# A change to a kernel

A Trainium2 kernel in raw Bass. Each change is traced through the code before it is run; then its result is given, and at the end why.

## The inputs

From the reference program:

~~~python
kernel_name = 'mk_prb_d1_jaxref_r8_9cd6d6'
~~~

The reference program's inputs, by name, type and shape:

~~~text
L0_attn_x: float32 [32, 256, 128]
L0_attn_W_x: float32 [256, 128]
L0_attn_b_x: float32 [256]
L0_attn_W_g: float32 [256, 128]
L0_attn_b_g: float32 [256]
L0_attn_conv_w: float32 [256, 1, 3]
L0_attn_conv_b: float32 [256]
L0_attn_A_raw: float32 [256, 16]
L0_attn_B_ssm: float32 [256, 16]
L0_attn_C_ssm: float32 [256, 16]
L0_attn_W_dt: float32 [256, 128]
L0_attn_b_dt: float32 [256]
L0_attn_W_out: float32 [128, 256]
L0_attn_b_out: float32 [128]
L0_attn_ln_g: float32 [128]
L0_attn_ln_b: float32 [128]
L0_ffn_W1: float32 [8, 128, 512]
L0_ffn_b1: float32 [8, 512]
L0_ffn_W2: float32 [8, 512, 128]
L0_ffn_b2: float32 [8, 128]
~~~

## The kernel

This version passes the check below. Parts that the changes do not touch are left out, as marked.

~~~python
from contextlib import ExitStack
import concourse.bass as bass
from concourse import mybir
ALU = mybir.AluOpType
ACT = mybir.ActivationFunctionType
AX_X = mybir.AxisListType.X
F32 = mybir.dt.float32
F32R = mybir.dt.float32r
BF16 = mybir.dt.bfloat16
I32 = mybir.dt.int32
U32 = mybir.dt.uint32
P = 128
Q = 32
NQ = P // Q
FT = 256
EPS = 1e-5
SOFT = 20.0
DT_MIN, DT_MAX = 0.001, 2.0
ROUND = 12582912.0
def ssm_moe_layer(nc, x, W_x, b_x, W_g, b_g, conv_w, conv_b, A_raw, B_ssm, C_ssm, W_dt, b_dt,
                  W_out, b_out, ln_g, ln_b, W1, b1, W2, b2, out):
    B, L, D = x.shape
    H, S = A_raw.shape
    E, _, DFF = W1.shape
    assert D == P and H % P == 0 and DFF % P == 0 and L % P == 0
    NTOK = B * L
    NT = NTOK // P
    HB = H // P
    KB = DFF // P
    NC = L // Q
    BC = B * NC
    CH = 512
    NCH = NTOK // CH
    TPC = CH // P
    NG = P // NQ
# ... lines 36 to 42 stand in the diff
    XT8 = NT // 8
    GB = 4
    NGATE = B // GB
    FH = FT // P
# ... lines 47 to 53 stand in the diff
        def sem(name):
# ... lines 55 to 61 stand in the diff
        RC = sb("RC", [P, HB, NTOK])
        XN = RA[:, :].rearrange("p (t d) -> p t d", d=D)
# ... lines 64 to 68 left out
        READ = RB[:, 1, NGRP * NQ * S:NGRP * NQ * S + NPAIR * P].rearrange("p (r m) -> p r m", m=P)
        RR = sb("RR", [P, 7 * CH], F32R)
        NSLOT = 4
# ... lines 72 to 78 stand in the diff
        W1h = [RR[:, o * DFF:(o + 1) * DFF] for o in (0, 1, 4)]
        W1l = [RR[:, o * DFF:(o + 1) * DFF] for o in (2, 3, 5)]
        XT = sb("XT", [P, 2 * FT], F32R)
        XTX = sb("XTX", [P, 4 * FT])
# ... lines 83 to 90 stand in the diff
        eb = [AR[:, (4 + s) * CH:(5 + s) * CH] for s in range(2)]
        junk = AR[:, 6 * CH:7 * CH]
        W2S = [AR[:, s * DFF:(s + 1) * DFF].rearrange("p (k d) -> p k d", k=KB) for s in range(3)]
# ... lines 94 to 100 left out
        YSB = AR[:, 8 * CH:9 * CH]
# ... lines 102 to 104 left out
        VC = sb("VC", [P, 8 + E * KB])
        bx, bg, bdt, cb = (VC[:, 2 * n:2 * n + 2] for n in range(4))
        B1C = VC[:, 8:8 + E * KB].rearrange("p (e k) -> p e k", e=E)
        cw = sb("cw", [P, HB, 3])
        cwn = sb("cwn", [P, HB, 3])
        cbn = sb("cbn", [P, HB])
        WoT = sb("WoT", [P, HB, D])
        b2s = sb("b2s", [P, 3, D])
        b2p = sb("b2p", [P, D])
# ... lines 114 to 120 left out
        Araw = sb("Araw", [P, HB, S])
# ... lines 122 to 125 left out
        sv = sb("sv", [P, HB, S])
        sv2 = sb("sv2", [P, HB, S])
        acc1 = sb("acc1", [P, HB, NCH])
        acc2 = sb("acc2", [P, HB, NCH])
        sumx = sb("sumx", [P, NCH])
        sumt = sb("sumt", [P, 1])
        dtv = sb("dtv", [P, HB, 2])
# ... lines 133 to 136 left out
        tsi = sb("tsi", [P, E], I32)
        consts = sb("consts", [P, 4])
        epst, softc, c15, rnd = (consts[:, n:n + 1] for n in range(4))
# ... lines 140 to 161 left out
        WT = carve(RC1, 3 * HB * P)
        WOP = carve(RC1, HB * P).rearrange("p (b h) -> p b h", b=HB)
        ST = carve(RC1, NT * 6).rearrange("p (t k) -> p t k", k=6)
        lt = [carve(RC1, NT) for _ in range(12)]
        xd = carve(RC1, 2 * NT).rearrange("p (t k) -> p t k", k=2)
        ti = carve(RC1, NT, I32)
        OH = carve(RC1, E * NT // 2, BF16)
        PI = carve(RC1, E * NT)
        PA = carve(RC1, E * NT)
        ONE = carve(RC1, E * NT)
        NUL = carve(RC1, P // 2, BF16)
        ONEB = carve(RC1, P // 2, BF16)
        e9 = carve(RC1, E + 1)
        ts9 = carve(RC1, E + 1)
# ... lines 176 to 198 left out
        PS = ctx.enter_context(nc.psum_tensor("PS", [P, 8, 512], F32))
        ps = [PS[:, n, :] for n in range(8)]
# ... lines 201 to 206 left out
        s_small = sem("small_loaded")
# ... lines 208 to 219 left out
        s_step = sem("pool_steps")
        s_step2 = sem("sync_steps")
# ... lines 222 to 230 left out
        s_wh = sem("weights_high_ready")
        s_wl = sem("weights_low_ready")
        s_vt = sem("vectors_transposed")
        s_vc = sem("vectors_ready")
# ... lines 235 to 238 left out
        s_wr = sem("weights_copied")
        s_rkd = sem("ranks_read")
        s_oh = sem("one_hot_ready")
        s_rank = sem("ranks_ready")
        s_bnd = sem("group_bounds_ready")
        s_pos = sem("positions_ready")
# ... lines 245 to 247 left out
        s_need = sem("blocks_needed_ready")
        s_needr = sem("blocks_needed_in_a_row")
        s_xt = [sem(f"chunk_transposed_{s}") for s in range(2)]
        s_hi = [sem(f"chunk_high_ready_{s}") for s in range(2)]
        s_lo = [sem(f"chunk_low_ready_{s}") for s in range(2)]
        s_pr = [[sem(f"projected_{n}_{hb}") for hb in range(HB)] for n in ("dt", "u", "g")]
        s_min = [sem(f"clamped_ready_{hb}") for hb in range(HB)]
# ... lines 255 to 257 left out
        s_ue = [sem(f"u_stored_{hb}") for hb in range(HB)]
        s_ge = [sem(f"z_stored_{hb}") for hb in range(HB)]
        s_exp = [sem(f"exp_ready_{hb}") for hb in range(HB)]
        s_ln = [sem(f"softplus_summed_{hb}") for hb in range(HB)]
        s_sig = sem("gate_piece_ready")
        s_asp = sem("a_softplus_input")
        s_asq = sem("a_softplus_done")
        s_earg = sem("exponents_ready")
# ... lines 266 to 274 stand in the diff
        s_b2 = sem("b2_pair_ready")
        s_xs = sem("sorted_tile_loaded")
        s_tt = sem("sorted_tile_transposed")
# ... lines 278 to 280 left out
        s_re = [sem(f"expert_{n}_relu") for n in "ab"]
        s_m2 = sem("expert_output_summed")
        s_ysb = sem("expert_output_in_sbuf")
        s_yad = sem("expert_bias_added")
        s_yst = sem("expert_output_stored")
# ... lines 286 to 304 left out
        ys_v = ys_dram.rearrange("(t h p) d -> t p h d", h=FH, p=P)
# ... lines 306 to 311 left out
        small = [(vrows[0:2, :], b_x.rearrange("(b p) -> b p", p=P)), (vrows[2:4, :], b_g.rearrange("(b p) -> b p", p=P)),
                 (vrows[4:6, :], b_dt.rearrange("(b p) -> b p", p=P)), (vrows[6:8, :], conv_b.rearrange("(b p) -> b p", p=P)),
                 (vrows[8:8 + E * KB, :], b1.rearrange("e (k p) -> (e k) p", p=P)),
                 (cw[:, :, :], conv_w.rearrange("(b p) o k -> p b (o k)", p=P)),
                 (Araw[:, :, :], A_raw.rearrange("(b p) s -> p b s", p=P)),
                 (Bssm[:, :, :], B_ssm.rearrange("(b p) s -> p b s", p=P)),
# ... lines 318 to 323 stand in the diff
            return bass.ds((i & 1) * FT, FT)
        def tile_of(region, i):
# ... lines 326 to 334 stand in the diff
            sp.sem_inc(s_yst, 32)
            for q in range(8):
                sp.dma_start(XN[:, q * XT8:(q + 1) * XT8, :], x_v[:, q * XT8:(q + 1) * XT8, :]).then_inc(s_x[q], 16)
            for dst, src in small:
                sp.dma_start(dst, src, allow_slow_non_contiguous=True).then_inc(s_small, 16)
            sp.wait_ge(s_zero, 1)
            for n in range(NZ):
                w = min(ZR, XSR - n * ZR) * D
                sp.dma_start(xs_z[:, n * ZR * D:n * ZR * D + w], ZERO[:, 0:w]).then_inc(s_fill, 16)
            for n in range(NY):
# ... lines 345 to 351 stand in the diff
            sp.wait_ge(s_nra, QT)
            def store_xn(c):
                if c >= 2:
                    sp.wait_ge(s_xt[c % 2], c // 2)
                sp.dma_start(xn_v[:, c * TPC:(c + 1) * TPC, :], XN[:, c * TPC:(c + 1) * TPC, :]).then_inc(s_xnd, 16)
            def load_w1(k):
# ... lines 358 to 369 stand in the diff
            def wait_rows(i):
                sp.wait_ge(s_ready, sp.value_load(needr[0:1, i], min_val=1, max_val=NT))
            def load_tile(t):
                for q in range(NQ):
                    part = xs_v[q][t] if isinstance(t, int) else xs_v[q][bass.ds(t, 1)].rearrange("o b k a -> b (o k) a")
                    sp.dma_start(XSIN[Q * q:Q * q + Q, slot(t)].rearrange("p (k a) -> p k a", a=Q), part).then_inc(s_xs, 16)
            wait_rows(slice(0, 1))
# ... lines 377 to 383 stand in the diff
            sp.wait_ge(s_xs, 16 * NQ)
            load_tile(1)
            for c in range(12, NCH):
                store_xn(c)
            sp.wait_ge(s_tt, 1)
            wait_rows(slice(2, 3))
            sp.wait_ge(s_xs, 2 * 16 * NQ)
            load_tile(2)
            for hb in range(HB):
                sp.wait_ge(s_exp[hb], NCH)
                sp.wait_ge(s_min[hb], NCH)
            load_w1(2)
            load_w1(3)
            load_w2(2)
            sp.wait_ge(s_tt, 2)
# ... lines 399 to 435 stand in the diff
            sp.sem_inc(s_step2, 1)
            sp.wait_ge(s_mat, 1)
            for n in range(NAR - 1):
                load_x(n)
            sp.wait_ge(s_tt, NTT)
            load_x(NAR - 1)
            sp.wait_ge(s_yps, PPB)
            sp.wait_ge(s_xnd, 16 * NCH)
# ... lines 444 to 460 left out
        def _(pool):
            nc.gpsimd.memset(ZERO, 0.0).then_inc(s_zero, 1)
# ... lines 463 to 467 left out
            nc.gpsimd.memset(NUL, 0.0).then_inc(s_const, 1)
# ... lines 469 to 482 left out
                nc.gpsimd.tensor_copy(WOP[:, hb, :].rearrange("p (a m w) -> p a m w", a=2, w=2),
                                      WRAW[:, 3 * HB + hb, :].rearrange("p (w m a) -> p a m w", w=2, a=2)).then_inc(s_wpm, 1)
# ... lines 485 to 518 stand in the diff
                if t < NT:
                    if t >= TPC:
                        progress = (s_min[0], s_min[1], s_ue[0], s_ue[1])[t % TPC]
                        pool.wait_ge(progress, min(t // TPC, NCH - 2))
# ... lines 523 to 529 left out
            for g in range(E):
                if 1 <= g < E - 1:
                    k = g + 2
                    pool.wait_ge(s_wph, k - 2)
                    nc.gpsimd.tensor_tensor(W1l[k % 3], W1RAW[raw_slot(k)], W1h[k % 3].bitcast(F32), ALU.subtract
# ... lines 535 to 552 stand in the diff
            for n in range(NB8):
                for t in range(TB8):
# ... lines 555 to 564 left out
        def _(act):
            act.sem_inc(s_ysb, 1)
# ... lines 567 to 571 left out
            def quarter(q):
                act.wait_ge(s_lnv, q + 1)
                c = slice(PIECES[q], PIECES[q + 1])
                nc.scalar.activation(lt[5][:, c], lt[1][:, c], ACT.Ln, bias=epst).then_inc(s_act, 1)
                act.wait_ge(s_act, q + 1)
                nc.scalar.activation(rstd[:, c], lt[5][:, c], ACT.Exp, scale=-0.5).then_inc(s_lny, 1)
            def high(s, i):
                act.wait_ge(s_xt[s], i + 1)
                if not isinstance(i, int) or i:
                    act.wait_ge(s_pr[2][HB - 1], i * 2 + (s - 1))
                nc.scalar.activation(xh[s], ps[s], ACT.Copy, accum_out=sumx[:, bass.ds(i * 2 + s, 1)]).then_inc(s_hi[s], 1)
# ... lines 583 to 589 stand in the diff
                                               bias=nmr[:, t:t + 1])
                ins.then_inc(s_nra, 1)
            def weights():
                act.wait_ge(s_wt, 4 * HB)
                PWH = PW[:, 0, :, :].rearrange("p j m -> p (j m)")
                for b, n in ((0, 4 * P), (1, 2 * P)):
                    w = slice(b * 4 * P, b * 4 * P + n)
                    nc.scalar.activation(WT[:, w], ps[b][:, 0:n], ACT.Copy).then_inc(s_wr, 1)
                    nc.scalar.activation(PWH[:, w], ps[b][:, 0:n], ACT.Copy).then_inc(s_wh, 1)
                nc.scalar.activation(WoT[:, :, :].rearrange("p b d -> p (b d)"), ps[3][:, 2 * P:4 * P], ACT.Copy).then_inc(s_wo, 1)
            for q in range(QT):
                quarter(q)
                if q == QT - 1:
                    act.wait_ge(s_vt, 1)
                    nc.scalar.activation(VC[:, :], ps[2][:, 0:8 + E * KB], ACT.Copy).then_inc(s_vc, 1)
# ... lines 605 to 607 left out
            def gate_input(c):
                for hb in range(HB):
                    act.wait_ge(s_pr[2][hb], c + 1)
                    nc.scalar.activation(RC[:, hb, bass.ds(c * CH, CH)], ps[6 + hb], ACT.Identity,
                                         bias=bg[:, hb:hb + 1]).then_inc(s_ge[hb], 1)
            def softplus(c, blocks=range(HB)):
                for hb in blocks:
                    act.wait_ge(s_min[hb], c + 1)
                    nc.scalar.activation(eb[hb], mb[hb], ACT.Exp).then_inc(s_exp[hb], 1)
                    act.wait_ge(s_exp[hb], c + 1)
# ... lines 618 to 638 stand in the diff
            gate_input(NCH - 2)
            def high_weights(k):
# ... lines 641 to 643 left out
            act.wait_ge(s_tt, 1)
            nc.scalar.activation(XT[:, 0:FT], XTF[:, 0:FT], ACT.Copy).then_inc(s_xtr, 1)
            softplus(NCH - 1)
            act.wait_ge(s_pr[2][HB - 1], NCH)
# ... lines 648 to 654 left out
            def place_tile(i):
                act.wait_ge(s_tt, i + 1)
                act.wait_ge(s_xlo, i)
                nc.scalar.activation(XT[:, 0:FT], XTF[:, slot(i)], ACT.Copy).then_inc(s_xtr, 1)
            def hidden(g, i):
                for n in range(2):
                    e = (g + n) % E
                    for k in range(KB):
                        if k % 2 == 0:
                            act.wait_ge(s_m1[n], i * KB + (k + 2))
                        nc.scalar.activation(HID[n][:, k, :], ps[2 * n + k // 2][:, (k % 2) * FT:(k % 2 + 1) * FT],
                                             ACT.Relu, bias=B1C[:, e, k:k + 1]).then_inc(s_re[n], 1)
            def output(i):
                act.wait_ge(s_m2, i + 1)
                act.wait_ge(s_yst, i * 16 + 16)
                for h in range(FH):
                    ins = nc.scalar.activation(YSB[:, bass.ds((i & 1) * FT + h * D, D)], ps[5 + h][:, 0:D], ACT.Copy, scale=0.5)
                ins.then_inc(s_ysb, 1)
            for hb in range(HB):
                act.wait_ge(s_ln[hb], NCH)
# ... lines 675 to 677 left out
            for hb in range(HB):
                act.wait_ge(s_ge[hb], NCH)
            gate_piece(0)
            output(0)
            def expert_tile(g, i):
                hidden(g, i)
                place_tile(i + 1)
                if g < 2:
                    with act.If(i < NPIECE):
                        gate_piece(nc.s_assert_within(i, 0, NPIECE - 1, skip_runtime_bounds_check_because="the If"))
                with act.If(i == TEXP):
# ... lines 689 to 698 stand in the diff
                    with act.If(bounds[2] < NPIECE):
                        with act.Fori(bounds[2], NPIECE) as n:
                            gate_piece(n)
                if 1 <= g < E - 1:
                    k = g + 2
                    act.wait_ge(s_m2, bounds[g])
# ... lines 705 to 758 left out
        def _(dve):
            count = [0]
            def link(ins):
                count[0] += 1
                ins.then_inc(s_dve, 1)
                dve.wait_ge(s_dve, count[0])
# ... lines 765 to 788 left out
            def statistics(q):
# ... lines 790 to 804 left out
                V.scalar_tensor_tensor(lt[1][:, c], lt[3][:, c], 1.0 / D, lt[2][:, c], ALU.mult, ALU.add).then_inc(s_lnv, 1)
            def scales(q):
# ... lines 807 to 811 left out
                link(V.tensor_tensor(a, y, y, ALU.mult))
                link(V.scalar_tensor_tensor(b_, lt[1][:, c], EPS, a, ALU.add, ALU.mult))
# ... lines 814 to 824 stand in the diff
            link(V.tensor_tensor(g_, f_, a_, ALU.is_gt))
            link(V.tensor_tensor(f_, f_, g_, ALU.subtract))
# ... lines 827 to 831 left out
            dve.wait_ge(s_iot, 3)
            V.scalar_tensor_tensor(OH.rearrange("p (e t) -> p e t", e=E),
# ... lines 834 to 843 stand in the diff
            PI3 = PI.rearrange("p (e t) -> p e t", e=E)
            link(V.tensor_copy(e9[:, 1:E + 1], PI3[:, :, NT - 1]))
            cnt, qf, gt, nt, pad = e8
            link(V.tensor_tensor(cnt, e9[:, 1:E + 1], e9[:, 0:E], ALU.subtract))
            V.tensor_tensor(PA, ps[6], PI, ALU.add).then_inc(s_rkd, 1)
            link(V.tensor_scalar(qf, cnt, 1.0, 1.0 / FT, ALU.max, ALU.mult))
            link(V.tensor_scalar(qf, qf, 0.5 - 0.5 / FT, ROUND, ALU.add, ALU.add))
            link(V.tensor_scalar(nt, qf, ROUND, None, ALU.subtract))
# ... lines 852 to 869 stand in the diff
            def low_tile(i):
                dve.wait_ge(s_xtr, i + 1)
                V.tensor_tensor(XT[:, FT:2 * FT], XTF[:, slot(i)], XT[:, 0:FT].bitcast(F32), ALU.subtract
                                ).then_inc(s_xlo, 1)
            done = [0]
            def tiles_to(n):
                for i in range(done[0], min(n, NTT)):
                    dve.wait_ge(s_xs, 16 * NQ * (i + 1))
                    if i >= 2:
                        dve.wait_ge(s_xlo, i - 1)
                        dve.wait_ge(s_tt, i - 1)
                    V.transpose(XTF[:, slot(i)].rearrange("p (k b) -> p k b", b=Q),
                                XSIN[:, slot(i)].rearrange("p (k a) -> p k a", a=Q)).then_inc(s_tt, 1)
                    done[0] = i + 1
            def step(s, i, last=False):
                c = i * 2 + s
                clamp(c, 0)
                if not last and not (isinstance(c, int) and c == 0):
                    low(1 - s, i + s)
                if last:
                    dve.wait_ge(s_hi[0], NCH // 2)
                    dve.wait_ge(s_hi[1], NCH // 2)
                    V.tensor_reduce(sumt[:, :], sumx[:, :], AX_X, ALU.add).then_inc(s_sumx, 1)
                    split_low(0)
                    low_tile(0)
                clamp(c, 1)
                if last:
                    dve.wait_ge(s_sumv, 1)
# ... lines 898 to 930 stand in the diff
            split_low(1)
            tiles_to(3)
            for hb in range(HB):
                dve.wait_ge(s_ue[hb], NCH)
# ... lines 935 to 941 left out
            for hb in range(HB):
                for n in range(NGATE):
# ... lines 944 to 948 left out
                    link(V.scalar_tensor_tensor(t3[:, :, 1:L], u3[:, :, 0:L - 1], cwn[:, hb, 0:1], t3[:, :, 1:L],
                                                ALU.mult, ALU.add))
# ... lines 951 to 956 stand in the diff
                    if hb == 0 and n == 0:
                        split_weights(2)
                    tiles_to(ahead(third + 1))
                    dve.wait_ge(s_sig, hb * NGATE + n + 1)
# ... lines 961 to 966 stand in the diff
                        dve.wait_ge(s_ready, NT)
                        dve.wait_ge(s_xnd, 16 * NCH)
                        dve.wait_ge(s_xt[0], NCH // 2)
                        dve.wait_ge(s_xt[1], NCH // 2)
# ... lines 971 to 974 left out
            for hb in range(HB):
# ... lines 976 to 982 stand in the diff
            link(V.tensor_scalar(dtv[:, :, 0], dtv[:, :, 0], 1.0 / NTOK, DT_MIN, ALU.mult, ALU.max))
            link(V.tensor_scalar(dtv[:, :, 0], dtv[:, :, 0], DT_MAX, None, ALU.min))
            dve.wait_ge(s_asq, 2)
# ... lines 986 to 1014 left out
            link(V.tensor_reduce(half4[:, :, :], identity[:, :].rearrange("p (q h s) -> p h q s", q=NQ, h=2), AX_X, ALU.add))
            link(V.tensor_reduce(half[:, :], half4[:, :, :], AX_X, ALU.add))
# ... lines 1017 to 1022 stand in the diff
            link(V.reciprocal(sv2[:, :, :], sv2[:, :, :]))
            link(V.tensor_tensor(sv[:, :, :], sv[:, :, :], sv2[:, :, :], ALU.mult))
# ... lines 1025 to 1070 left out
            for hb in range(HB):
                ins = V.transpose(TB.rearrange("p (b g i) -> p b i g", b=HB, i=Q + 1)[:, hb],
# ... lines 1073 to 1079 stand in the diff
                    src = slice(Q * q, Q * (q + 1))
                    dst = slice(Q * (2 * (q // 2) + ab), Q * (2 * (q // 2) + ab + 1))
                    m = Q * (2 * ab + q % 2)
                    V.tensor_scalar(READ[dst, :, m:m + Q], RT[src, ab, :, 0:Q], half[src, q % 2:q % 2 + 1], None, ALU.mult)
                    ins = V.tensor_scalar(AP2[dst, q % 2, :], RT[src, ab, :, Q], half[src, q % 2:q % 2 + 1], None, ALU.mult)
                if ab == 0:
# ... lines 1086 to 1094 stand in the diff
            tiles_to(MAXT + 1)
            def y_piece(hb, n):
# ... lines 1097 to 1103 left out
            def add_x(n):
                dve.wait_ge(s_gat[n], 16 * TB8)
# ... lines 1106 to 1112 stand in the diff
                dve.wait_ge(s_d0, 2 * q + 2)
                dve.wait_ge(s_inj, q + 1)
                V.tensor_tensor_scan(SX[q % 2], D0[q % 2], ps[q % 2], 0.0, ALU.mult, ALU.add).then_inc(s_scan, 1)
# ... lines 1116 to 1200 left out
        def _(pe):
            T = nc.tensor
            pe.wait_ge(s_const, 6)
            pe.wait_ge(s_wraw, 64)
            for n in range(4 * HB):
# ... lines 1206 to 1209 left out
                T.transpose(ps[bank][:, (n % 4) * P:(n % 4 + 1) * P], src, identity[:, :]).then_inc(s_wt, 1)
            pe.wait_ge(s_small, 16 * NSMALL)
            R = 8 + E * KB
            T.transpose(ps[2][:, 0:R], vrows[:, :], identity[0:R, 0:R]).then_inc(s_vt, 1)
            def transpose_chunk(s, i):
# ... lines 1215 to 1218 left out
                if i:
                    pe.wait_ge(s_lo[s], i)
                for t in range(TPC):
                    ins = T.transpose(ps[s][:, t * P:(t + 1) * P], XN[:, t0 + t, :], identity[:, :])
                ins.then_inc(s_xt[s], 1)
# ... lines 1224 to 1233 stand in the diff
                    free = (s_min, s_ue, s_ge)[j]
                    for hb in range(HB):
                        if not isinstance(c, int) or c:
                            pe.wait_ge(free[hb], c)
                        n, bank = j * HB + hb, ps[2 + 2 * j + hb]
# ... lines 1239 to 1257 stand in the diff
            transpose_chunk(1, i)
            project(0, i)
# ... lines 1260 to 1266 left out
            for hb in range(HB):
                pe.wait_ge(s_min[hb], NCH)
            for g in range(E):
                if g == 0:
                    pe.wait_ge(s_ws, 1)
                    pe.wait_ge(s_w2[0], 32)
                    pe.wait_ge(s_sumr, 1)
                with pe.Fori(bounds[g], bounds[g + 1]) as i:
                    pe.wait_ge(s_xlo, i + 1)
                    for n in range(2):
# ... lines 1277 to 1281 left out
                        for k in range(KB):
# ... lines 1283 to 1286 left out
                            T.matmul(bank, W1l[slot][:, w], XT[:, 0:FT], start=False, stop=True).then_inc(s_m1[n], 1)
                    if g == 0:
                        pe.wait_ge(s_ue[1], NCH)
# ... lines 1290 to 1390 left out
~~~

## The check

Each version is built for the chip and then run in the instruction-level simulator with its race detector on. The run must end, and the outputs must be finite and agree with the reference within bounds. A version can fail by a data race, a semaphore race, a deadlock, NaN or inf, wrong values, a read of memory that it has not written, or a refusal by the build. The simulator fills memory that was never written with NaN and refuses most reads of bytes that still belong to an earlier tile. The race detector takes semaphore waits and drains, with what follows from them, as order. Queue order serves between TensorE's matmuls and transposes, except in the row-tile case below; on another engine it does not order a compute instruction's write after an earlier compute instruction's read, whatever the distance. It also counts as data races, when nothing orders them, two engines on one PSUM bank and 32-partition quadrant, reads included; two matmuls from different row tiles of one tiling mode into one bank and quadrant; and two Pool instructions in which different Q7 cores both read or both write the same 16 partitions, the cores being counted from each operand's start partition. A wait on an engine's compute instruction covers its earlier compute instructions. Most reads of SBUF or PSUM bytes last written under another tensor's name are refused, padding included.

## Change 1, to the kernel above

~~~diff
--- before.py
+++ after.py
@@ -36,7 +36,7 @@
     NPAIR = HB * NG // 2
     PPB = NG // 2
     MAXT = (NTOK + E * (FT - 1)) // FT
-    ROWS = (MAXT + 4) * FT
+    ROWS = (MAXT + 3) * FT
     PIECES = [0, NT // 8, NT // 2, NT]
     QT = len(PIECES) - 1
     NACT = [6, 12, 23]
@@ -47,7 +47,7 @@
     CUT = [0, 4, 6, 8, 10, 12, 14, 16]
     NF = len(CUT) - 1
     NYP = 8
-    NLOW = 3
+    NLOW = 4
     with ExitStack() as ctx:
         def sb(name, shape, dt=F32):
             return ctx.enter_context(nc.sbuf_tensor(name, shape, dt))
@@ -55,7 +55,6 @@
             return ctx.enter_context(nc.semaphore(name))
         xs_dram = nc.dram_tensor("sorted_tokens", [ROWS, D], F32).ap()
         ys_dram = nc.dram_tensor("sorted_outputs", [ROWS, D], F32).ap()
-        zero_dram = nc.dram_tensor("zero_row", [1, NTOK // 2], F32).ap()
         xn_dram = nc.dram_tensor("normalised_tokens", [NTOK, D], F32).ap()
         RA = sb("RA", [P, NTOK])
         RB = sb("RB", [P, HB, NTOK])
@@ -72,7 +71,7 @@
         iot = sb("iot", [P, 2 + E])
         tile1, tile256, e64 = iot[:, 0:1], iot[:, 1:2], iot[:, 2:2 + E]
         need = sb("need", [P, 1], I32)
-        needr = sb("needr", [1, MAXT + 4], I32)
+        needr = sb("needr", [1, MAXT + 3], I32)
         xh = [RR[:, s * CH:(s + 1) * CH] for s in range(2)]
         xl = [RR[:, (2 + s) * CH:(3 + s) * CH] for s in range(2)]
         PW = RR[:, 4 * CH:4 * CH + 2 * 3 * HB * P].rearrange("p (v j m) -> p v j m", v=2, m=P)
@@ -83,8 +82,7 @@
         XTF, XSIN = XTX[:, 0:2 * FT], XTX[:, 2 * FT:4 * FT]
         NTT = MAXT + 3
         TEXP = 26
-        TZERO = 27
-        assert TEXP < TZERO < NTOK // FT
+        assert TEXP < NTOK // FT
         AR = sb("AR", [P, 11 * CH])
         ZERO = AR[:, 0:2 * CH]
         mb = [AR[:, (2 + s) * CH:(3 + s) * CH] for s in range(2)]
@@ -266,9 +264,6 @@
         s_eexp = sem("decays_ready")
         s_jv = sem("iotas_ready")
         s_mat = sem("matrices_ready")
-        s_zrow = sem("zero_row_stored")
-        s_gdone = sem("gates_done")
-        s_rzero = sem("reading_matrix_cleared")
         s_w1 = [sem(f"w1_loaded_{s}") for s in range(4)]
         s_w2 = [sem(f"w2_loaded_{s}") for s in range(3)]
         s_ws = sem("w1_split")
@@ -318,6 +313,7 @@
                  (Cssm[:, :, :], C_ssm.rearrange("(b p) s -> p b s", p=P)),
                  (lng[:, :], ln_g.rearrange("(o d) -> o d", o=1).broadcast_to([P, D])),
                  (lnb[:, :], ln_b.rearrange("(o d) -> o d", o=1).broadcast_to([P, D])),
+                 (b2s[:, 0, :], b2[0:1, :].broadcast_to([P, D])), (b2s[:, 1, :], b2[1:2, :].broadcast_to([P, D])),
                  (bo[:, :], b_out.rearrange("(o d) -> o d", o=1).broadcast_to([P, D]))]
         NSMALL = len(small)
         def slot(i):
@@ -326,9 +322,10 @@
             return region[:, slot(i)].rearrange("p (h d) -> p h d", h=FH)
         def gate_cols(n):
             return slice(n * GB * L, (n + 1) * GB * L)
-        def expert_bounds(eng):
+        def expert_bounds(eng, groups=range(1, E + 1)):
             eng.wait_ge(s_bnd, 1)
-            return [0, *nc.values_load_multi_w_load_instructions(tsi[0:1, :], engines=(eng.engine,), min_val=1, max_val=MAXT)[1]]
+            c = slice(groups[0] - 1, groups[-1])
+            return [*nc.values_load_multi_w_load_instructions(tsi[0:1, c], engines=(eng.engine,), min_val=1, max_val=MAXT)[1]]
         block = ctx.enter_context(nc.Block())
         @block.sync
         def _(sp):
@@ -345,7 +342,6 @@
                 w = min(ZR, YR - n * ZR) * D
                 sp.dma_start(ys_dram[NTOK:ROWS, :].rearrange("(p r) d -> p (r d)", p=P)[:, n * ZR * D:n * ZR * D + w],
                              ZERO[:, 0:w]).then_inc(s_fily, 16)
-            sp.dma_start(zero_dram.rearrange("o (r c) -> (o r) c", c=2 * CH), ZERO[0:NTOK // (4 * CH), :]).then_inc(s_zrow, 16)
             for k in range(2):
                 sp.dma_start(W1RAW[raw_slot(k)], W1[k]).then_inc(s_w1[raw_slot(k)], 16)
             sp.wait_ge(s_nrm, QT)
@@ -358,12 +354,15 @@
                 sp.dma_start(W1RAW[raw_slot(k)], W1[k % E]).then_inc(s_w1[raw_slot(k)], 16)
             def load_w2(k):
                 sp.dma_start(W2S[k % 3], W2[k % E].rearrange("(k p) d -> p k d", p=P)).then_inc(s_w2[k % 3], 16)
-                sp.dma_start(b2s[:, k % 3, :], b2[k % E:k % E + 1, :].broadcast_to([P, D])).then_inc(s_w2[k % 3], 16)
+                if k < 2:
+                    sp.sem_inc(s_w2[k], 16)
+                else:
+                    sp.dma_start(b2s[:, k % 3, :], b2[k % E:k % E + 1, :].broadcast_to([P, D])).then_inc(s_w2[k % 3], 16)
             for c in range(6):
                 store_xn(c)
-            bounds = expert_bounds(sp)
+            bounds = [0, *expert_bounds(sp)]
             sp.wait_ge(s_need, 1)
-            sp.dma_start(needr[:, :], need[0:MAXT + 4, 0:1], allow_slow_non_contiguous=True).then_inc(s_needr, 16)
+            sp.dma_start(needr[:, :], need[0:MAXT + 3, 0:1], allow_slow_non_contiguous=True).then_inc(s_needr, 16)
             for c in range(6, 12):
                 store_xn(c)
             sp.wait_ge(s_needr, 16)
@@ -377,7 +376,6 @@
             load_tile(0)
             sp.wait_ge(s_fill, 16 * NZ)
             sp.wait_ge(s_fily, 16 * NY)
-            sp.wait_ge(s_zrow, 16)
             for s in range(2):
                 load_w2(s)
             wait_rows(slice(1, 2))
@@ -399,37 +397,52 @@
             wait_rows(slice(3, 4))
             sp.wait_ge(s_xs, 3 * 16 * NQ)
             load_tile(3)
+            sp.wait_ge(s_tt, 3)
+            wait_rows(slice(4, 5))
+            sp.wait_ge(s_xs, 4 * 16 * NQ)
+            load_tile(4)
+            def store_tile(i):
+                sp.wait_ge(s_yad, i + 1)
+                sp.sem_inc(s_step2, 1)
+                sp.wait_ge(s_yst, i * 16 + 32)
+                sp.sem_inc(s_step2, 1)
+                sp.dma_start(ys_v[bass.ds(i, 1)].rearrange("o p h d -> p (o h) d"), tile_of(YSB, i)).then_inc(s_yst, 16)
+            def expert_tile(i):
+                store_tile(i - 1)
+                with sp.If(i >= 2):
+                    sp.wait_ge(s_xs, i * (16 * NQ) + 3 * 16 * NQ)
+                    sp.sem_inc(s_step2, 1)
+                    sp.wait_ge(s_tt, i + 2)
+                    sp.sem_inc(s_step2, 1)
+                    wait_rows(bass.ds(i + 3, 1))
+                    sp.sem_inc(s_step2, 1)
+                    load_tile(i + 3)
             for g in range(E):
-                if 1 <= g < E - 1:
-                    sp.wait_ge(s_m2, bounds[g])
-                    load_w2(g + 2)
                 if 1 <= g <= E - 3:
                     if g == 1:
                         sp.wait_ge(s_ws, 3)
                     else:
                         sp.wait_ge(s_wps, g - 1)
                     load_w1(g + 3)
-                with sp.Fori(bounds[g], bounds[g + 1]) as i:
-                    sp.wait_ge(s_xs, i * (16 * NQ) + 4 * 16 * NQ)
-                    sp.sem_inc(s_step2, 1)
-                    sp.wait_ge(s_tt, i + 3)
-                    sp.sem_inc(s_step2, 1)
-                    wait_rows(bass.ds(i + 4, 1))
-                    sp.sem_inc(s_step2, 1)
-                    load_tile(i + 4)
-                    sp.wait_ge(s_yad, i + 1)
-                    sp.sem_inc(s_step2, 1)
-                    sp.wait_ge(s_yst, i * 16 + 32)
-                    sp.sem_inc(s_step2, 1)
-                    sp.dma_start(ys_v[bass.ds(i, 1)].rearrange("o p h d -> p (o h) d"), tile_of(YSB, i)).then_inc(s_yst, 16)
+                if 1 <= g < E - 1:
+                    sp.wait_ge(s_m2, bounds[g])
+                    load_w2(g + 2)
+                if g == 0:
+                    with sp.If(bounds[1] > 1):
+                        with sp.Fori(1, bounds[1]) as i:
+                            expert_tile(i)
+                else:
+                    with sp.Fori(bounds[g], bounds[g + 1]) as i:
+                        expert_tile(i)
+            store_tile(bounds[E] - 1)
             def load_x(n):
                 sp.dma_start(XB[n], x_v[:, n * TB8:(n + 1) * TB8, :]).then_inc(s_xg[n], 16)
             def load_xn(n):
                 sp.dma_start(VV[n], xn_v[:, n * TB8:(n + 1) * TB8, :]).then_inc(s_xr[n], 16)
-            sp.wait_ge(s_xs, bounds[E] * (16 * NQ) + 4 * 16 * NQ)
+            sp.wait_ge(s_xs, bounds[E] * (16 * NQ) + 3 * 16 * NQ)
             sp.sem_inc(s_step2, 1)
             sp.wait_ge(s_tt, bounds[E] + 3)
-            sp.sem_inc(s_xs, 16 * NQ * (NTT - NTOK // FT - 4))
+            sp.sem_inc(s_xs, 16 * NQ * (NTT - NTOK // FT - 3))
             sp.wait_ge(s_m2, bounds[E])
             sp.sem_inc(s_step2, 1)
             sp.wait_ge(s_yst, bounds[E] * 16 + 32)
@@ -485,34 +498,35 @@
             for q in range(QT):
                 pool.wait_ge(s_nmr, q + 1)
                 for t in range(PIECES[q], PIECES[q + 1] - NACT[q]):
+                    if q == QT - 2 and t == PIECES[q] + 8:
+                        pool.wait_ge(s_wr, 2)
+                        pool.wait_ge(s_wh, 2)
+                        nc.gpsimd.tensor_tensor(PW[:, 1, :, :].rearrange("p j m -> p (j m)"), WT,
+                                                PW[:, 0, :, :].rearrange("p j m -> p (j m)").bitcast(F32), ALU.subtract).then_inc(s_wl, 1)
                     ins = nc.gpsimd.tensor_scalar(XN[:, t, :], XN[:, t, :], mean[:, t:t + 1], rstd[:, t:t + 1],
                                                   ALU.subtract, ALU.mult)
                 ins.then_inc(s_nrm, 1)
-                if q == QT - 2:
-                    pool.wait_ge(s_wr, 2)
-                    pool.wait_ge(s_wh, 2)
-                    nc.gpsimd.tensor_tensor(PW[:, 1, :, :].rearrange("p j m -> p (j m)"), WT,
-                                            PW[:, 0, :, :].rearrange("p j m -> p (j m)").bitcast(F32), ALU.subtract).then_inc(s_wl, 1)
             pool.wait_ge(s_nrm, QT)
             pool.wait_ge(s_nra, QT)
             def prepare(g):
-                pool.wait_ge(s_w2[g % 3], 32 * (g // 3 + 1))
-                pool.wait_ge(s_w2[(g + 1) % 3], 32 * ((g + 1) // 3 + 1))
-                if g >= 1:
+                if g == 0:
+                    pool.wait_ge(s_small, 16 * NSMALL)
+                else:
+                    pool.wait_ge(s_w2[g % 3], 32 * (g // 3 + 1))
+                    pool.wait_ge(s_w2[(g + 1) % 3], 32 * ((g + 1) // 3 + 1))
                     pool.wait_ge(s_yad, bounds[g])
                 nc.gpsimd.tensor_tensor(b2p[:, :], b2s[:, g % 3, :], b2s[:, (g + 1) % 3, :], ALU.add).then_inc(s_b2, 1)
                 pool.wait_ge(s_b2, 3 * g + 1)
                 nc.gpsimd.tensor_scalar(b2p[:, :], b2p[:, :], 0.5, 0.0, ALU.mult, ALU.add).then_inc(s_b2, 1)
                 pool.wait_ge(s_b2, 3 * g + 2)
-                pool.wait_ge(s_small, 16 * NSMALL)
                 nc.gpsimd.tensor_tensor(b2p[:, :], b2p[:, :], lnb[:, :], ALU.add).then_inc(s_b2, 1)
                 pool.wait_ge(s_b2, 3 * g + 3)
-            bounds = expert_bounds(pool)
+            prepare(0)
+            total, = expert_bounds(pool, [E])
+            bounds = [0, *expert_bounds(pool, [1])]
             pool.wait_ge(s_pos, 1)
             pool.wait_ge(s_fill, 16 * NZ)
             for t in range(NT + NSLOT):
-                if t == NT:
-                    prepare(0)
                 if t >= NSLOT:
                     pool.wait_ge(s_scat[t % NSLOT], 16 * (t // NSLOT))
                     pool.sem_inc(s_ready, 1)
@@ -535,18 +549,22 @@
                                             ).then_inc(s_wps, 1)
                 if g >= 1:
                     prepare(g)
+                    bounds += expert_bounds(pool, [g + 1])
                 with pool.Fori(bounds[g], bounds[g + 1]) as i:
-                    pool.wait_ge(s_ysb, i + 2)
-                    nc.gpsimd.tensor_tensor(tile_of(YSB, i), tile_of(YSB, i), b2p[:, :].rearrange("p (o d) -> p o d", o=1).broadcast_to([P, FH, D]),
-                                            ALU.add).then_inc(s_yad, 1)
+                    with pool.If(i >= 1):
+                        pool.wait_ge(s_ysb, i + 2)
+                        pool.sem_inc(s_step, 1)
+                        pool.wait_ge(s_yad, i)
+                        nc.gpsimd.tensor_tensor(tile_of(YSB, i), tile_of(YSB, i), b2p[:, :].rearrange("p (o d) -> p o d", o=1).broadcast_to([P, FH, D]),
+                                                ALU.add).then_inc(s_yad, 1)
                     with pool.If(i >= NLOW - 2):
-                        with pool.If(i < bounds[E] - 1):
+                        with pool.If(i < total - 1):
                             low_part(i + 2)
-            pool.wait_ge(s_m2, bounds[E])
+            pool.wait_ge(s_m2, total)
             pool.sem_inc(s_step, 1)
-            pool.wait_ge(s_tt, bounds[E] + 3)
+            pool.wait_ge(s_tt, total + 3)
             pool.sem_inc(s_xlo, NTT - NTOK // FT)
-            pool.wait_ge(s_yst, bounds[E] * 16 + 32)
+            pool.wait_ge(s_yst, total * 16 + 32)
             pool.sem_inc(s_step, 1)
             pool.wait_ge(s_mat, 1)
             early = 6 * NPAIR // 5
@@ -583,7 +601,7 @@
             def normalise(q):
                 act.wait_ge(s_nmr, q + 1)
                 for t in range(PIECES[q + 1] - NACT[q], PIECES[q + 1]):
-                    if t == NT - 12:
+                    if t == NT - NACT[QT - 1]:
                         high(0, 0)
                         high(1, 0)
                     ins = nc.scalar.activation(XN[:, t, :], XN[:, t, :], ACT.Identity, scale=rstd[:, t:t + 1],
@@ -618,21 +636,23 @@
                     nc.scalar.activation(eb[hb], eb[hb], ACT.Ln, bias=1.0, accum_out=acc1[:, hb, bass.ds(c, 1)]
                                          ).then_inc(s_ln[hb], 1)
             act.wait_ge(s_vc, 1)
-            bounds = expert_bounds(act)
-            act.wait_ge(s_pos, 1)
+            gate_input(0)
             softplus(0)
             high(0, 1)
-            gate_input(0)
             softplus(1)
-            act.wait_ge(s_asp, 1)
-            nc.scalar.activation(sv[:, :, :], sv[:, :, :], ACT.Exp).then_inc(s_asq, 1)
-            act.wait_ge(s_asq, 1)
-            nc.scalar.activation(sv[:, :, :], sv[:, :, :], ACT.Ln, bias=1.0).then_inc(s_asq, 1)
+            bounds = [0]
             for i in range(1, NCH // 2 - 1):
                 for s in range(2):
                     high(1 - s, i + s)
                     gate_input(i * 2 + (s - 1))
                     softplus(i * 2 + s)
+                    if i == 1:
+                        bounds += expert_bounds(act, range(4 * s + 1, 4 * s + 5))
+                if i == 2:
+                    act.wait_ge(s_asp, 1)
+                    nc.scalar.activation(sv[:, :, :], sv[:, :, :], ACT.Exp).then_inc(s_asq, 1)
+                    act.wait_ge(s_asq, 1)
+                    nc.scalar.activation(sv[:, :, :], sv[:, :, :], ACT.Ln, bias=1.0).then_inc(s_asq, 1)
             high(1, NCH // 2 - 1)
             gate_input(NCH - 3)
             softplus(NCH - 2)
@@ -689,10 +709,6 @@
                     act.wait_ge(s_earg, 1)
                     nc.scalar.activation(EX, EX, ACT.Exp).then_inc(s_eexp, 1)
                     nc.scalar.activation(ER, ER, ACT.Exp).then_inc(s_eexp, 1)
-                with act.If(i == TZERO):
-                    act.wait_ge(s_gdone, 1)
-                    act.wait_ge(s_zrow, 16)
-                    act.dma_start(RB[:, 1, NTOK // 2:NTOK], zero_dram.broadcast_to([P, NTOK // 2])).then_inc(s_rzero, 16)
                 output(i)
             for g in range(E):
                 if g == 2:
@@ -814,11 +830,25 @@
                 link(V.tensor_scalar(a, b_, -0.5, 1.5, ALU.mult, ALU.add))
                 link(V.tensor_tensor(y, y, a, ALU.mult))
                 V.scalar_tensor_tensor(nmr[:, c], mean[:, c], -1.0, rstd[:, c], ALU.mult, ALU.mult).then_inc(s_nmr, 1)
+            def low(s, i):
+                dve.wait_ge(s_hi[s], i + 1)
+                V.tensor_tensor(xl[s], ps[s], xh[s].bitcast(F32), ALU.subtract).then_inc(s_lo[s], 1)
+            def clamp(c, hb):
+                dve.wait_ge(s_pr[0][hb], c + 1)
+                if not isinstance(c, int) or c:
+                    dve.wait_ge(s_exp[hb], c)
+                V.scalar_tensor_tensor(mb[hb], ps[2 + hb], bdt[:, hb:hb + 1], softc.broadcast_to([P, CH]), ALU.add, ALU.min,
+                                       accum_out=acc2[:, hb, bass.ds(c, 1)]).then_inc(s_min[hb], 1)
+            def store_u(c, hb):
+                dve.wait_ge(s_pr[1][hb], c + 1)
+                V.tensor_tensor(RB[:, hb, bass.ds(c * CH, CH)], ps[4 + hb], bx[:, hb:hb + 1].broadcast_to([P, CH]),
+                                ALU.add).then_inc(s_ue[hb], 1)
             for q in range(QT):
                 statistics(q)
             scales(QT - 1)
             link(V.tensor_tensor(xd, xd, rstd[:, :].rearrange("p (t o) -> p t o", o=1).broadcast_to([P, NT, 2]), ALU.mult))
             link(V.tensor_tensor(lt[0], xd[:, :, 0], xd[:, :, 1], ALU.add))
+            low(0, 0)
             s_, a_, f_, g_, h_, w_ = lt[0], lt[1], lt[2], lt[3], lt[5], lt[7]
             link(V.scalar_tensor_tensor(a_, s_, -1.0, s_, ALU.mult, ALU.max))
             link(V.scalar_tensor_tensor(f_, a_, ROUND, rnd.broadcast_to([P, NT]), ALU.add, ALU.subtract))
@@ -834,10 +864,8 @@
                                    h_.rearrange("p (o t) -> p o t", o=1).broadcast_to([P, E, NT]), float(NT),
                                    e64.rearrange("p (e o) -> p e o", o=1).broadcast_to([P, E, NT]),
                                    ALU.mult, ALU.is_equal).then_inc(s_oh, 1)
-            def low(s, i):
-                dve.wait_ge(s_hi[s], i + 1)
-                V.tensor_tensor(xl[s], ps[s], xh[s].bitcast(F32), ALU.subtract).then_inc(s_lo[s], 1)
-            low(0, 0)
+            dve.wait_ge(s_vc, 1)
+            clamp(0, 0)
             low(1, 0)
             dve.wait_ge(s_rank, 2)
             link(V.tensor_tensor_scan(PI, ONE, ps[7], 0.0, ALU.mult, ALU.add))
@@ -852,18 +880,14 @@
             link(V.tensor_tensor_scan(ts9[:, 1:E + 1], ONE[:, 0:E], nt, 0.0, ALU.mult, ALU.add))
             V.tensor_copy(tsi[:, :], ts9[:, 1:E + 1]).then_inc(s_bnd, 1)
             link(V.scalar_tensor_tensor(pad, ts9[:, 0:E], float(FT), e9[:, 0:E], ALU.mult, ALU.subtract))
+            clamp(0, 1)
+            for hb in range(HB):
+                store_u(0, hb)
             PA3 = PA.rearrange("p (e t) -> p e t", e=E)
             link(V.tensor_tensor(PA3, pad.rearrange("p (e o) -> p e o", o=1).broadcast_to([P, E, NT]), PA3, ALU.add))
             link(V.tensor_tensor(PA, PA, OH, ALU.mult))
             link(V.tensor_reduce(lt[10], PA.rearrange("p (e t) -> p t e", e=E), AX_X, ALU.add))
             V.tensor_copy(posi[:, :], lt[10]).then_inc(s_pos, 1)
-            dve.wait_ge(s_vc, 1)
-            def clamp(c, hb):
-                dve.wait_ge(s_pr[0][hb], c + 1)
-                if not isinstance(c, int) or c:
-                    dve.wait_ge(s_exp[hb], c)
-                V.scalar_tensor_tensor(mb[hb], ps[2 + hb], bdt[:, hb:hb + 1], softc.broadcast_to([P, CH]), ALU.add, ALU.min,
-                                       accum_out=acc2[:, hb, bass.ds(c, 1)]).then_inc(s_min[hb], 1)
             def split_low(k):
                 dve.wait_ge(s_wsh, k + 1)
                 V.tensor_tensor(W1l[k % 3], W1RAW[raw_slot(k)], W1h[k % 3].bitcast(F32), ALU.subtract).then_inc(s_ws, 1)
@@ -898,33 +922,32 @@
                     V.scalar_tensor_tensor(bdtm[:, :], bdt, float(NTOK), ps[1][:, 0:HB], ALU.mult, ALU.add
                                            ).then_inc(s_sumr, 1)
                 for hb in range(HB):
-                    dve.wait_ge(s_pr[1][hb], c + 1)
-                    V.tensor_tensor(RB[:, hb, bass.ds(c * CH, CH)], ps[4 + hb], bx[:, hb:hb + 1].broadcast_to([P, CH]),
-                                    ALU.add).then_inc(s_ue[hb], 1)
-            step(0, 0)
-            one2, oneS = (ONE[:, 0:n].rearrange("p (b k) -> p b k", b=HB) for n in (HB, HB * S))
-            V.scalar_tensor_tensor(sv[:, :, :], Araw[:, :, :], SOFT, oneS, ALU.min, ALU.mult).then_inc(s_asp, 1)
-            link(V.scalar_tensor_tensor(sv2[:, :, :], Araw[:, :, :], SOFT, oneS, ALU.subtract, ALU.mult))
-            link(V.scalar_tensor_tensor(sv2[:, :, :], sv2[:, :, :], 0.0, oneS, ALU.max, ALU.mult))
-            V.tensor_scalar(cwn[:, :, 1:2], cw[:, :, 1:2], -0.5, 0.5, ALU.mult, ALU.add)
-            for k in (0, 2):
-                V.scalar_tensor_tensor(cwn[:, :, k:k + 1], cw[:, :, k:k + 1], -0.5, one2, ALU.mult, ALU.mult)
-            V.scalar_tensor_tensor(cbn[:, :], cb, -0.5, ONE[:, 0:HB], ALU.mult, ALU.mult)
+                    store_u(c, hb)
             step(1, 0)
-            sel, blk = lt[0][:, 0:2 * E].rearrange("p (k e) -> p k e", k=2), lt[3][:, 0:2]
-            V.scalar_tensor_tensor(gt, ts9[:, 0:E], tile1, ONE[:, 0:E], ALU.is_lt, ALU.mult)
-            link(V.scalar_tensor_tensor(qf, pad, -1.0, tile256.broadcast_to([P, E]), ALU.mult, ALU.add))
-            V.scalar_tensor_tensor(gt, ts9[:, 1:E + 1], tile1, gt, ALU.is_ge, ALU.mult)
-            link(V.tensor_tensor(qf, qf, e9[:, 1:E + 1], ALU.min))
-            V.tensor_tensor(sel[:, 0, :], gt, qf, ALU.mult)
-            link(V.tensor_tensor(sel[:, 1, :], gt, e64, ALU.mult))
-            link(V.tensor_reduce(blk, sel, AX_X, ALU.add))
-            link(V.scalar_tensor_tensor(PA, PI, blk[:, 0:1], ONE, ALU.is_lt, ALU.mult, accum_out=cnt[:, 0:1]))
-            link(V.scalar_tensor_tensor(cnt[:, 1:2], cnt[:, 0:1], blk[:, 1:2], ONE[:, 0:1], ALU.subtract, ALU.add))
-            V.scalar_tensor_tensor(need[:, :], cnt[:, 1:2], 1.0, ONE[:, 0:1], ALU.max, ALU.mult).then_inc(s_need, 1)
             for i in range(1, NCH // 2 - 1):
                 step(0, i)
+                if i == 1:
+                    sel, blk = lt[0][:, 0:2 * E].rearrange("p (k e) -> p k e", k=2), lt[3][:, 0:2]
+                    V.scalar_tensor_tensor(gt, ts9[:, 0:E], tile1, ONE[:, 0:E], ALU.is_lt, ALU.mult)
+                    link(V.scalar_tensor_tensor(qf, pad, -1.0, tile256.broadcast_to([P, E]), ALU.mult, ALU.add))
+                    V.scalar_tensor_tensor(gt, ts9[:, 1:E + 1], tile1, gt, ALU.is_ge, ALU.mult)
+                    link(V.tensor_tensor(qf, qf, e9[:, 1:E + 1], ALU.min))
+                    V.tensor_tensor(sel[:, 0, :], gt, qf, ALU.mult)
+                    link(V.tensor_tensor(sel[:, 1, :], gt, e64, ALU.mult))
+                    link(V.tensor_reduce(blk, sel, AX_X, ALU.add))
+                    link(V.scalar_tensor_tensor(PA, PI, blk[:, 0:1], ONE, ALU.is_lt, ALU.mult, accum_out=cnt[:, 0:1]))
+                    link(V.scalar_tensor_tensor(cnt[:, 1:2], cnt[:, 0:1], blk[:, 1:2], ONE[:, 0:1], ALU.subtract, ALU.add))
+                    V.scalar_tensor_tensor(need[:, :], cnt[:, 1:2], 1.0, ONE[:, 0:1], ALU.max, ALU.mult).then_inc(s_need, 1)
                 step(1, i)
+                if i == 1:
+                    one2, oneS = (ONE[:, 0:n].rearrange("p (b k) -> p b k", b=HB) for n in (HB, HB * S))
+                    V.scalar_tensor_tensor(sv[:, :, :], Araw[:, :, :], SOFT, oneS, ALU.min, ALU.mult).then_inc(s_asp, 1)
+                    link(V.scalar_tensor_tensor(sv2[:, :, :], Araw[:, :, :], SOFT, oneS, ALU.subtract, ALU.mult))
+                    link(V.scalar_tensor_tensor(sv2[:, :, :], sv2[:, :, :], 0.0, oneS, ALU.max, ALU.mult))
+                    V.tensor_scalar(cwn[:, :, 1:2], cw[:, :, 1:2], -0.5, 0.5, ALU.mult, ALU.add)
+                    for k in (0, 2):
+                        V.scalar_tensor_tensor(cwn[:, :, k:k + 1], cw[:, :, k:k + 1], -0.5, one2, ALU.mult, ALU.mult)
+                    V.scalar_tensor_tensor(cbn[:, :], cb, -0.5, ONE[:, 0:HB], ALU.mult, ALU.mult)
             tiles_to(2)
             step(0, NCH // 2 - 1)
             step(1, NCH // 2 - 1, last=True)
@@ -951,6 +974,8 @@
                     if hb == 0 and n == 0:
                         low_tile(1)
                         tiles_to(4)
+                    elif hb == 0 and n == 1:
+                        low_tile(3)
                     link(V.scalar_tensor_tensor(t3[:, :, 0:L - 1], u3[:, :, 1:L], cwn[:, hb, 2:3], t3[:, :, 0:L - 1],
                                                 ALU.mult, ALU.add))
                     third = 3 * (hb * NGATE + n)
@@ -961,6 +986,10 @@
                     link(V.scalar_tensor_tensor(TG, z, 1.0, TG, ALU.subtract, ALU.mult))
                     if hb == 0 and n == 0:
                         low_tile(2)
+                        dve.wait_ge(s_ysb, 2)
+                        dve.wait_ge(s_b2, 3)
+                        V.tensor_tensor(YSB[:, 0:FT].rearrange("p (h d) -> p h d", h=FH), YSB[:, 0:FT].rearrange("p (h d) -> p h d", h=FH),
+                                        b2p[:, :].rearrange("p (o d) -> p o d", o=1).broadcast_to([P, FH, D]), ALU.add).then_inc(s_yad, 1)
                     link(V.tensor_tensor(z, u, TG, ALU.add))
                     tiles_to(ahead(third + 2) if third else 5)
                     if hb == 0 and n == 0:
@@ -976,7 +1005,7 @@
                 dve.wait_ge(s_min[hb], NCH)
                 dve.wait_ge(s_ln[hb], NCH)
             dve.wait_ge(s_sumr, 1)
-            V.tensor_reduce(dtv[:, :, 0], acc1[:, :, :], AX_X, ALU.add).then_inc(s_gdone, 1)
+            V.tensor_reduce(dtv[:, :, 0], acc1[:, :, :], AX_X, ALU.add)
             link(V.tensor_reduce(dtv[:, :, 1], acc2[:, :, :], AX_X, ALU.add))
             link(V.tensor_tensor(dtv[:, :, 1], bdtm[:, :], dtv[:, :, 1], ALU.subtract))
             link(V.tensor_tensor(dtv[:, :, 0], dtv[:, :, 0], dtv[:, :, 1], ALU.add))
@@ -1017,6 +1046,8 @@
             link(V.tensor_reduce(quad[:, :], identity[:, :].rearrange("p (q i) -> p q i", q=NQ), AX_X, ALU.add))
             link(V.tensor_tensor(odd[:, :], quad[:, 0:2], quad[:, 2:4], ALU.add))
             tiles_to(29)
+            for n in range(NCH // 2, NCH):
+                V.memset(RB[:, 1, n * CH:(n + 1) * CH], 0.0)
             dve.wait_ge(s_eexp, 1)
             V.tensor_scalar(sv[:, :, :], EX[:, :, :, 1], -1.0, None, ALU.add)
             link(V.tensor_scalar(sv2[:, :, :], Aneg[:, :, :], 1e-6, None, ALU.add))
@@ -1073,7 +1104,6 @@
                                   RD[:, hb])
             link(ins)
             tiles_to(35)
-            dve.wait_ge(s_rzero, 16)
             RT = TB.rearrange("p (r a i) -> p a r i", a=2, i=Q + 1)
             for ab in range(2):
                 for q in range(NQ):
@@ -1086,9 +1116,9 @@
                     tiles_to(36)
             link(ins)
             link(V.tensor_tensor(A32[:, :], AP2[:, 0, :], AP2[:, 1, :], ALU.add))
-            bounds = expert_bounds(dve)
+            total, = expert_bounds(dve, [E])
             tiles_to(MAXT)
-            dve.wait_ge(s_re[0], bounds[E] * KB)
+            dve.wait_ge(s_re[0], total * KB)
             for n in range(2):
                 ins = V.memset(ps[n][:, :].rearrange("p (b c) -> p b c", c=NC)[:, :, 0], 0.0)
             ins.then_inc(s_mat, 1)
@@ -1106,7 +1136,7 @@
                 dve.wait_ge(s_xg[n], 16)
                 V.tensor_tensor(GA[n], GA[n], XB[n], ALU.add).then_inc(s_xb, 1)
             XQ = (DPB - 3, DPB + 1, DPB + 4)
-            dve.wait_ge(s_m2, bounds[E])
+            dve.wait_ge(s_m2, total)
             for q in range(NDUO):
                 if q >= 2:
                     dve.wait_ge(s_yps, 2 * q - 2)
@@ -1224,10 +1254,7 @@
             pe.wait_ge(s_wh, 2)
             transpose_chunk(0, 0)
             transpose_chunk(1, 0)
-            pe.wait_ge(s_oh, 1)
-            T.matmul(ps[6], NUL, OH, start=True, stop=True).then_inc(s_rank, 1)
-            T.matmul(ps[7], ONEB, OH, start=True, stop=True).then_inc(s_rank, 1)
-            def project(s, i, parts=range(3)):
+            def project(s, i, parts=range(3), with_bounds=range(0)):
                 c = i * 2 + s
                 pe.wait_ge(s_lo[s], i + 1)
                 for j in parts:
@@ -1239,19 +1266,24 @@
                         T.matmul(bank, PW[:, 0, n, :], xh[s], start=True, stop=False)
                         T.matmul(bank, PW[:, 0, n, :], xl[s], start=False, stop=False)
                         T.matmul(bank, PW[:, 1, n, :], xh[s], start=False, stop=True).then_inc(s_pr[j][hb], 1)
+                        if n < len(with_bounds):
+                            bounds.extend(expert_bounds(pe, [with_bounds[n]]))
             pe.wait_ge(s_wl, 1)
             pe.wait_ge(s_wo, 1)
             pe.wait_ge(s_vc, 1)
-            project(0, 0, [0, 1])
+            project(0, 0, [0])
+            pe.wait_ge(s_oh, 1)
+            T.matmul(ps[6], NUL, OH, start=True, stop=True).then_inc(s_rank, 1)
+            T.matmul(ps[7], ONEB, OH, start=True, stop=True).then_inc(s_rank, 1)
+            project(0, 0, [1])
             pe.wait_ge(s_rkd, 1)
             project(0, 0, [2])
             transpose_chunk(0, 1)
-            project(1, 0, [0, 1])
-            bounds = expert_bounds(pe)
-            project(1, 0, [2])
+            bounds = [0]
+            project(1, 0, with_bounds=range(1, 5))
             for i in range(1, NCH // 2 - 1):
                 transpose_chunk(1, i)
-                project(0, i)
+                project(0, i, with_bounds=range(5, E + 1) if i == 1 else range(0))
                 transpose_chunk(0, i + 1)
                 project(1, i)
             i = NCH // 2 - 1
~~~

### Trace

1. Inventory, in diff order.
- `ROWS`, `needr` shrink by one tile. `NLOW` becomes 4. `zero_dram`, `TZERO`, `s_zrow`, `s_gdone` and `s_rzero` go.
- `small` gains `b2s` rows 0 and 1. `expert_bounds` takes groups.
- SP: `needr` DMA shorter, `load_w2` uses `sem_inc` for k<2, `load_tile(4)` is hoisted, and stores lag one trip.
- Pool: the `s_wl` subtraction moves inside piece 1, `prepare(0)` comes first, bounds are loaded per group, and the bias add skips i=0.
- ACT: `high(.,0)` moves earlier, the `s_pos` wait goes, `gate_input(0)` moves up, and the `s_asp` work moves to i=2.
- DVE: `low`, `clamp` and `store_u` of chunk 0 interleave with routing. The `need` block moves after `step(0,1)` and the `sv` block after `step(1,1)`. `low_tile(3)`, a YSB add and RB memsets are new.
- PE: rank matmuls sit between parts 0 and 1 of chunk 0, and bounds load inside `project`.

2. Sizes. `V.tensor_tensor(PA, ps[6], PI, ...)` makes E*NT = 512. ACT's ranges 1..4 and 5..8 give E=8, so NT=64, NTOK=8192, NCH=16, MAXT=10232//256=39 and NTT=42. The `needr` width is 42. SP's last index is i+3 = 38+3 = 41, inside. ROWS is 42*256, and tiles 0..41 fit.

3. SP tile counts. Tiles 0..4 are loaded before the loop, and trip i≥2 loads i+3. After the last trip, bE+3 tiles are loaded, matching `bounds[E] * (16 * NQ) + 3 * 16 * NQ`. The top-up `NTT - NTOK // FT - 3` follows from that. The wait for trip 2 is 5*64, the five loaded tiles, with `s_tt` ≥ 4. Since slot 1 last held tile 3, that wait frees it.

4. Stores. Trip i stores i-1, and the tail stores bE-1. `output(i)` needs `s_yst` ≥ 16i+16 with 32 preset, so output(2) needs store 0, issued in SP's trip 1. At a group change SP waits `s_m2 >= bounds[g]`. That needs output(bounds[g]-2), hence stores through bounds[g]-4, while SP has done bounds[g]-2. No cycle. When bounds[1]=1 the If skips the loop and group 1's first trip stores tile 0.

5. `s_yad`. DVE adds tile 0 after `s_ysb` ≥ 2 (one preset, one from output(0)) and `s_b2` ≥ 3. Pool's trip 1 waits `s_yad` ≥ 1 before its own increment, so the increments are ordered. Operands are SBUF fp32 on both engines.

6. b2 rows. `prepare(0)` waits for all of `small`. `s_w2[0]` gets 16 from the DMA and 16 from `sem_inc`, and PE's 32 holds. Does `load_w2(3)` overwrite b2s row 0 before prepare(0) has read it? It waits for `s_m2` ≥ 1, which follows tile 0, hence `s_ready`, hence the Pool code after prepare(0)'s `s_b2` waits. Ordered.

7. Low parts. DVE does tiles 0..3, and Pool does i+2 from i=2, thus 4 onward. `low_tile(3)` needs `s_xtr` ≥ 4, from `place_tile(3)` in ACT's trip 2, which wants `s_tt` ≥ 4 (done) and `s_xlo` ≥ 3 (low_tile(2), done). Whether `gate_piece` waits on DVE is left out. With several tiles per expert only pieces 0 and 1 precede it.

8. Chunk 0 start. Pool's range in piece 1 is 8..19, so t=16 occurs once and `s_wl` is signalled once. DVE issues low(0,0), one-hot, clamp(0,0). PE does project part 0 (needs `s_lo[0]`, `s_wl`, `s_vc`), then rank, then part 1. DVE reads ranks after clamp(0,0) and low(1,0), then raises `s_rkd`, which frees PE's part 2. ACT's `gate_input(0)` waits only for part 2. No cycle here.

9. PE bounds: n=0..3 extend with groups 1..4 and later 5..8, totalling 9 entries with the leading 0. ACT's list is the same. Pool appends bounds[g+1] before its loop g.

10. RB memsets clear columns 4096..8191 of block 1 on DVE, the same bytes as the old DMA. The gate work on DVE precedes them, and later `link` waits cover them before READ is written. Lines 986 to 1014 are left out.

11. What did removing the `s_pos` wait and moving `need` do to RC? `gate_input(c)` writes `RC[:, 1, c*512:(c+1)*512]`, and the routing scratch is carved from RC1. Counting from WT: WT 0..767, WOP 768..1023, ST 1024..1407, lt[0] 1408..1471, lt[1] 1472..1535, lt[3] 1600..1663. PI, PA and ONE lie from 2624 on. gate_input(0) and (1) cover 0..1023. WT is last read before `s_wl`, and PE needs that before projecting, so gate_input(0) is ordered. gate_input(1) follows softplus(1), which needs clamp(1,1), after `s_pos`.

12. gate_input(2) covers 1024..1535, which includes lt[0]. ACT order in i=1: high(1,1), gate_input(1), softplus(2), bounds, high(0,2), gate_input(2). Its DVE-side order comes from softplus(2): `act.wait_ge(s_min[hb], c + 1)`, meaning clamp(2,1). Formerly the `need` block stood before `step(0, 1)`, so clamp(2,1) covered it. Now DVE runs clamp(2,0), low(1,1), clamp(2,1), store_u(2,0), store_u(2,1), and only then writes `sel` in `lt[0][:, 0:16]` and reads it in `tensor_reduce(blk, sel, ...)`.

13. Does another wait order them? gate_input(2) waits `s_pr[2][hb]` ≥ 3. PE's project(0,1) needs `s_lo[0]` ≥ 2 (given in step(1,0)), `s_min` ≥ 2, `s_ue` ≥ 2 and `s_ge` ≥ 2, all met before step(0,1) ends. high(0,2) needs transpose_chunk(0,2), gated by `s_lo[0]` ≥ 2, and `s_pr[2][1]` ≥ 3. Nothing waits on `s_need` or `s_ue` ≥ 3. In the other direction, DVE does not wait for `s_ge` before `sel`. The two accesses are unordered, and an overwritten `sel` would also corrupt `need`.

14. The overlap rests on WT standing near the start of RC1. Lines 140 to 161, holding RC1 and `carve`, are left out; an earlier carve of 128 or more columns would push lt[0] past 1535. The `sv` block after step(1,1) uses only ONE, which, counting from WT, lies in chunks 7 and 8, written much later. That one is safe.

15. Weighing. SP, Pool and PE rework closes. The single open place is lt[0] in the moved `need` block against ACT's gate_input(2), a write-write and read-write pair that no wait orders if the printed carves begin the region. The forecast is a data race, with the unseen start of RC1 as the main doubt.

Verdict before the run: it fails with a data race (chance of passing: 42 in 100).

### Result

The version failed with a data race.

~~~text
RaceCondition: Single-core race (core 0)
WRITE(b2s) without proper synchronization with prior op READ(b2s) which is Pool instruction #167, but this WRITE is only synchronized with Pool instructions through #166. The current op is SDMA packets on HWDGE queue of SP (qSPDynamicHW) engines 0,1,2,3,4,5,6,7,8,9,10,11,12,13,14,15 (#213 on engine 0).
Prior Instruction I-1955 :  PL TensorTensor wait:S[expert_bias_added]>=R[Pool_tmp_load_tsi_1892] out=[dt.float32@b2p_set:[[128, 128], [1, 128]]] in=[dt.float32@b2s_set:[[384, 128], [1, 128]], dt.float32@b2s_set+128:[[384, 128], [1, 128]]] op=AluOpType.add  update:S[b2_pair_ready]++1
Current Instruction I-759 :  SP DMACopy out=[dt.float32@b2s_set:[[384, 128], [1, 128]]] in=[dt.float32@in_L0_ffn_b2_dram_set+768:[[0, 128], [1, 128]]] queue=qSPDynamicHW mode=Copy oob_is_err=True cce_op=AluOpType.bypass single_packet=False ant_dge_precooked=True  update:S[w2_loaded_0]+=16
~~~

## Trying a fix

Offset 768 in the SP DMA is 6 * 128, so it is `load_w2(6)`, issued at g = 4 into `b2s` row 0. The Pool read of rows 0 and 1, after a wait on `s_yad`, is the first addition of `prepare(3)`. SP waits only for `s_m2` >= `bounds[4]`, which PE can reach without that read. Formerly SP's trips of group 3 waited for `s_yad` through `bounds[4]`, and those additions follow `prepare(3)`. The changed `store_tile(i - 1)` stops at tile `bounds[4] - 2`; with one tile in group 3 that tile is in group 2. `s_wps` >= 3 covers only Pool's preceding subtraction, fitting #166 against #167. A repair can order every `load_w2(g + 2)` after the read in `prepare(g - 1)`. `s_b2` >= 3 * g - 2 counts exactly that read and keeps the lagged stores.

~~~diff
--- before.py
+++ after.py
@@ -427,4 +427,5 @@
                 if 1 <= g < E - 1:
                     sp.wait_ge(s_m2, bounds[g])
+                    sp.wait_ge(s_b2, 3 * g - 2)
                     load_w2(g + 2)
                 if g == 0:
~~~

At g = 4 the wait is for 10, the first increment of `prepare(3)`, and the same formula serves g = 1 to 6. Pool waits between its `s_b2` increments, so the count is ordered. No cycle appears: `prepare(g - 1)` needs biases already issued and tiles whose stores SP has passed. The `lt[0]` pair of step 12 was not reported although its code runs earlier. The main risk is a hidden fault in later groups or the tail. Chance of passing: 77 in 100.

The patched version passed the check.

The pass bears out the cause: the added wait cures the fault, though the patched version was not run on a chip. It keeps the lagged stores. The `W2S` DMA in `load_w2` now waits for `s_b2` as well, which only the `b2s` DMA needs. Placing the wait between those two DMAs would avoid that.

## Why change 1 failed

The deciding rule is the check's: a write must come after an earlier read on another engine by semaphore waits or drains, with what follows from them. The Trainium skill's overview likewise says engines run in parallel and synchronise only through semaphores. Before the change, SP's own wait for each tile's bias addition protected the slot, because every group has at least one tile (`ALU.max`). The run's count is not printed, so one tile in group 3 is inferred. On a chip row 6 could replace row 3 before Pool reads it, giving a wrong bias.

The trace in hindsight. The outcome was right by a wrong cause: steps 12 and 13 blamed `lt[0]` against gate_input(2), but the message names `b2s`.

Step 15 is false: "SP, Pool and PE rework closes"; the order of `load_w2(6)` after `prepare(3)` was open. Step 4 had the deciding fact, SP one store behind at a group change, but tested it only for a cycle. Step 6 tested only `load_w2(3)`. Step 13's "Nothing waits on `s_need` or `s_ue` ≥ 3" is false as worded: SP waits for `s_need` before the `needr` DMA, and PE's project(1,1) waits for `s_ue` ≥ 3. No printed line leads from either wait to gate_input(2).

The `lt[0]` suspicion rested on the left-out `RC1` and `carve`. The patched version does not alter those lines and passed, so under this check that pair is disjoint or ordered by lines not shown; which of the two is not settled.

To carry over. When a consumer loop is made to lag one trip, recount at each group boundary, with a one-tile group, which reads its last wait still covers before a shared slot is reloaded.
